# A change to a kernel

A Trainium2 kernel in Tile. Each change is traced through the code before it is run; then its result is given, and at the end why.

## The inputs

From the reference program:

~~~python
kernel_name = 'mk_adaln_d1_jaxref_r4_683526'
_drawn_inputs = setup_inputs
def setup_inputs(seed: int=0):
    np.random.seed(seed)
    _w = jnp.asarray
    def _L0_attn_setup():
        import jax, jax.numpy as jnp
        import numpy as np
        import math
        B, T, E = (1, 512, 256)
        H = 16
        D = E // H
        L = 64
        key = jax.random.key(seed)
        ks = jax.random.split(key, 7)
        s = lambda fan: 1.0 / math.sqrt(fan)
        return {'hidden_states': jax.random.normal(ks[0], (B, T, E), dtype=jnp.float32), 'Wq': jax.random.normal(ks[1], (E, E), dtype=jnp.float32) * s(E), 'Wk_down': jax.random.normal(ks[2], (L, E), dtype=jnp.float32) * s(E), 'Wv_down': jax.random.normal(ks[3], (L, E), dtype=jnp.float32) * s(E), 'q_to_latent': jax.random.normal(ks[4], (H, D, L), dtype=jnp.float32) * s(D), 'v_up': jax.random.normal(ks[5], (H, L, D), dtype=jnp.float32) * s(L), 'Wout': jax.random.normal(ks[6], (E, E), dtype=jnp.float32) * s(E)}
    _L0_attn_in = _L0_attn_setup()
    def _L0_ffn_setup():
        import jax, jax.numpy as jnp
        import numpy as np
        import math
        E = 16
        TOP_K = 2
        D = 256
        F = 1024
        SH = 512
        key = jax.random.key(seed)
        ks = jax.random.split(key, 10)
        s = lambda k, shape, fan: jax.random.normal(k, shape, jnp.float32) / np.sqrt(fan)
        return {'x': jax.random.normal(ks[0], (32, 64, D), jnp.float32), 'gate_w': s(ks[1], (E, D), D), 'up_w': s(ks[2], (E, F, D), D), 'up_b': s(ks[3], (E, F), D), 'gw': s(ks[4], (E, F, D), D), 'gb': s(ks[5], (E, F), D), 'down_w': s(ks[6], (E, D, F), F), 'down_b': s(ks[7], (E, D), F), 'sh_gate_w': s(ks[8], (SH, D), D), 'sh_up_w': s(ks[9], (SH, D), D), 'sh_down_w': s(jax.random.fold_in(key, 11), (D, SH), SH)}
    _L0_ffn_in = _L0_ffn_setup()
    _L0_c = _w((lambda *s: np.random.randn(*s).astype(np.float32) * 0.05)(8, 256))
    _L0_wmod = _w((lambda *s: np.random.randn(*s).astype(np.float32) * 0.05)(256, 6 * 256) * 256 ** (-0.5))
    _d = {'L0_attn_hidden_states': _L0_attn_in['hidden_states'], 'L0_attn_Wq': _L0_attn_in['Wq'], 'L0_attn_Wk_down': _L0_attn_in['Wk_down'], 'L0_attn_Wv_down': _L0_attn_in['Wv_down'], 'L0_attn_q_to_latent': _L0_attn_in['q_to_latent'], 'L0_attn_v_up': _L0_attn_in['v_up'], 'L0_attn_Wout': _L0_attn_in['Wout'], 'L0_ffn_gate_w': _L0_ffn_in['gate_w'], 'L0_ffn_up_w': _L0_ffn_in['up_w'], 'L0_ffn_up_b': _L0_ffn_in['up_b'], 'L0_ffn_gw': _L0_ffn_in['gw'], 'L0_ffn_gb': _L0_ffn_in['gb'], 'L0_ffn_down_w': _L0_ffn_in['down_w'], 'L0_ffn_down_b': _L0_ffn_in['down_b'], 'L0_ffn_sh_gate_w': _L0_ffn_in['sh_gate_w'], 'L0_ffn_sh_up_w': _L0_ffn_in['sh_up_w'], 'L0_ffn_sh_down_w': _L0_ffn_in['sh_down_w'], 'L0_c': _L0_c, 'L0_wmod': _L0_wmod}
    _x0 = _d['L0_attn_hidden_states']
    _d['L0_attn_hidden_states'] = jax.random.normal(jax.random.fold_in(jax.random.key(seed), 1), (8, 512, 256), dtype=_x0.dtype)
    del _x0
    return _d
def setup_inputs(seed=0):
    import zlib
    import numpy as np
    out = dict(_drawn_inputs(seed))
    spreads = {}
    factors = {'L0_ffn_up_b': 5.241, 'L0_ffn_gb': 5.091, 'L0_ffn_down_b': 6.25}
    for name, (base, spread) in spreads.items():
        noise = np.random.default_rng([zlib.crc32(name.encode()), seed]).standard_normal(out[name].shape)
        drawn = base * np.exp(spread * noise) if base else spread * noise
        out[name] = jnp.asarray(drawn.astype(out[name].dtype))
    for name, factor in factors.items():
        out[name] = (out[name] * factor).astype(out[name].dtype)
    return out
~~~

## The kernel

This version passes the check below. Parts that the changes do not touch are left out, as marked.

~~~python
from collections import deque
from contextlib import ExitStack
import numpy as np
import concourse.bass as bass
import concourse.tile as tile
from concourse import mybir
from concourse._compat import with_exitstack
from concourse.masks import make_identity
F32 = mybir.dt.float32
BF16 = mybir.dt.bfloat16
I32 = mybir.dt.int32
AF = mybir.ActivationFunctionType
ALU = mybir.AluOpType
AX = mybir.AxisListType
PSUM = bass.MemoryType.PSUM
DRAM = bass.MemoryType.DRAM
P = 128
B, T, D = 8, 512, 256
H, DH, L = 16, 16, 64
HS = 32
NG = 4
TT = T // P
NT = B * TT
KC = D // P
E, FF, CAP, SH = 16, 1024, 512, 512
NF = FF // P
NS = SH // P
# ... lines 28 to 33 stand in the diff
LN2_HI = 0.693359375
LN2_LO = -2.12194440e-4
EXP_C = [1.9875691500e-4, 1.3981999507e-3, 8.3334519073e-3, 4.1665795894e-2, 1.6666665459e-1, 5.0000001201e-1]
ROUND = 12582912.0
@with_exitstack
def block_kernel(ctx: ExitStack, tc: tile.TileContext, a: dict, out: bass.AP):
# ... lines 40 to 53 stand in the diff
    out_v = out.rearrange("(n p) d -> p n d", p=P)
    x_v = a["x"].rearrange("(n p) d -> p n d", p=P)
    x_all = const.tile([P, NT, D], F32, name="x_all")
# ... lines 57 to 63 stand in the diff
    neg_half = const.tile([P, TT], F32, name="neg_half")
    saT = const.tile([P, KC, B], F32, name="saT")
    caT = const.tile([P, KC, B], F32, name="caT")
    mv = const.tile([P, NT, 2], F32, name="mv")
    rstd = const.tile([P, NT], F32, name="rstd")
    mv2 = const.tile([P, NT, 2], F32, name="mv2")
    rstd2 = const.tile([P, NT], F32, name="rstd2")
    scores = const.tile([P, NT, E], F32, name="scores")
    pos_lo = const.tile([P, E, NT], F32, name="pos_lo")
    pos_hi = const.tile([P, E, NT], F32, name="pos_hi")
    ffn = ExitStack()
    h2p = ffn.enter_context(tc.tile_pool(name="h2p", bufs=1, side="right"))
    fp = ffn.enter_context(tc.tile_pool(name="ffp", bufs=1, side="right"))
    h2T = h2p.tile([P, KC, B * T], F32, name="h2T")
    wgate = h2p.tile([P, KC, E], F32, name="wgate")
# ... lines 79 to 82 left out
    wp = att.enter_context(tc.tile_pool(name="attw", bufs=1))
# ... lines 84 to 94 left out
    wq = wp.tile([P, KC, NG * P], F32, name="wq")
    nc.sync.dma_start(wq, a["wq"].rearrange("(k p) n -> p k n", p=P))
    wlat = wp.tile([P, NG * P], F32, name="wlat")
    nc.sync.dma_start(wlat, a["wlat"])
    wmod1 = fp.tile([P, 2, KC, 512], F32, name="wmod1", tag="mid")
# ... lines 100 to 102 left out
    wout = wp.tile([P, KC, D], F32, name="wout")
    nc.sync.dma_start(wout, a["wout"].rearrange("(k p) n -> p k n", p=P))
    for b in range(2, B):
        load_x(b)
    nc.sync.dma_start(wgate, a["wgate"].rearrange("(k p) n -> p k n", p=P))
    nc.sync.dma_start(shg, a["shg"].rearrange("(k p) n -> p k n", p=P))
    nc.sync.dma_start(shu, a["shu"].rearrange("(k p) n -> p k n", p=P))
    nc.sync.dma_start(shd, a["shd"].rearrange("(k p) n -> p k n", p=P))
    nc.gpsimd.memset(neg_half, -0.5)
# ... lines 112 to 118 stand in the diff
        nc.gpsimd.memset(m, 0.0)
    v = wp.tile([P, TT, H, HS], F32, name="v")
    nc.gpsimd.memset(v, 0.0)
    nc.gpsimd.memset(v[:, :, :, DH : DH + 1], 1.0)
    nc.gpsimd.memset(ones, 1.0)
    nc.gpsimd.affine_select(
        out=before, in_=ones, pattern=[[1, P]], compare_op=ALU.is_gt, fill=0.0, base=0, channel_multiplier=-1
    )
    nc.gpsimd.iota(iota, pattern=[[1, P]], base=0, channel_multiplier=0, allow_small_or_imprecise_dtypes=True)
    nc.gpsimd.iota(tok[:, :, 0], pattern=[[1, NT]], base=0, channel_multiplier=0, allow_small_or_imprecise_dtypes=True)
    nc.gpsimd.iota(tok[:, :, 1], pattern=[[0, NT]], base=0, channel_multiplier=1, allow_small_or_imprecise_dtypes=True)
    def stats(n, dst):
        st = ap.tile([P, 6], F32, name="st", tag="st", bufs=4)
        nc.vector.bn_stats(st, x_all[:, n, :])
        nc.vector.bn_aggr(dst[:, n, :], st)
    def inv_std(b, dst, src):
        n = slice(b * TT, (b + 1) * TT)
        nc.vector.tensor_scalar_add(dst[:, n], src[:, n, 1], EPS)
        nc.gpsimd.tensor_tensor(dst[:, n], dst[:, n], neg_half, ALU.pow)
# ... lines 138 to 141 left out
    nc.scalar.activation(sc, cT, AF.Tanh, scale=0.5)
# ... lines 143 to 178 left out
    class Shared:
        def __init__(self, b, early):
            self.b, self.early = b, early
        def begin(self):
            self.mid = fp.tile([P, NS, T], F32, name="mid", tag="mid")
            self.gb = fp.tile([P, D], F32, name="gb", tag="gb")
            nc.sync.dma_start(self.gb, mod_d[self.b, 3 * D : 4 * D].partition_broadcast(P))
        def product(self, ps, w, f):
            for c in range(KC):
                nc.tensor.matmul(
                    ps,
                    lhsT=w[:, c, f * P : (f + 1) * P],
                    rhs=h2T[:, c, self.b * T : (self.b + 1) * T],
# ... lines 192 to 194 left out
        def gate(self, f):
            if f == 0:
                flush()
                self.begin()
# ... lines 199 to 206 stand in the diff
                nc.scalar.activation(self.sg, pg, AF.Tanh, scale=0.5)
                nc.vector.scalar_tensor_tensor(self.sg, self.sg, 1.0, pg, ALU.add, ALU.mult)
            else:
                nc.scalar.activation(self.sg, pg, AF.Silu)
        def up(self, f):
            mid, sg = self.mid[:, f, :], self.sg
            if self.early:
                pu = bank("pu2")
# ... lines 215 to 221 stand in the diff
        def down(self, i):
            flush()
            i2, ii = divmod(i, 2)
            if ii == 0:
                self.py = bank("py2").rearrange("p (i d) -> p i d", d=D)
            for f in range(NS):
                nc.tensor.matmul(
                    self.py[:, ii, :],
# ... lines 230 to 234 left out
            if ii == 1:
                if self.early:
                    self.put(self.py, i2)
                else:
                    later.append(lambda py=self.py: self.put(py, i2))
        def put(self, py, i2):
            ysb = fp.tile([P, 2, D], F32, name="ysb", tag="ysb", bufs=2)
            nc.vector.tensor_tensor(ysb, py, self.gb.unsqueeze(1).to_broadcast([P, 2, D]), ALU.mult)
            n = self.b * TT + 2 * i2
            nc.gpsimd.tensor_tensor(ysb, ysb, x_all[:, n : n + 2, :], ALU.add)
            nc.sync.dma_start(out_v[:, n : n + 2, :], ysb)
        def units(self):
            for f in range(NS):
                yield 1.75, lambda f=f: self.gate(f)
                yield 1.75, lambda f=f: self.up(f)
            for i in range(TT):
                yield 1.75, lambda i=i: self.down(i)
    class Second:
# ... lines 253 to 259 stand in the diff
            nc.sync.dma_start(
# ... lines 261 to 279 stand in the diff
                nc.tensor.transpose(pt[:, i * P : (i + 1) * P], self.row[:, i, c * P : (c + 1) * P], ident)
            nc.scalar.copy(h2T[:, c, self.b * T : (self.b + 1) * T], pt)
        def score(self):
            n0 = self.b * TT
            pz = bank("pz")[:, 0 : TT * E].rearrange("p (i e) -> p i e", e=E)
# ... lines 285 to 293 left out
            nc.vector.tensor_scalar(scores[:, self.n, :], pz, 87.0, -87.0, ALU.min, ALU.max)
    def sigmoid(b0, nb):
        n = slice(b0 * TT, (b0 + nb) * TT)
        z = scores[:, n, :].rearrange("p n e -> p (n e)")
        def t(name, dt=F32):
            return fp.tile([P, 2 * TT * E], dt, name=name, tag=name)[:, 0 : nb * TT * E]
# ... lines 300 to 303 left out
        nc.vector.scalar_tensor_tensor(r, k, LN2_HI, z, ALU.mult, ALU.add)
        yield
        nc.vector.scalar_tensor_tensor(r, k, LN2_LO, r, ALU.mult, ALU.add)
        nc.vector.tensor_scalar_mul(p, r, -EXP_C[0])
        for i, c in enumerate([*EXP_C[1:], 1.0]):
            nc.vector.scalar_tensor_tensor(p, p, -c if i % 2 else c, r, ALU.add, ALU.mult)
            if i % 4 == 1:
                yield
        nc.vector.scalar_tensor_tensor(p, p, 1.0, two_k.bitcast(F32), ALU.add, ALU.mult)
        nc.vector.tensor_scalar_add(p, p, 1.0)
        nc.vector.reciprocal(z, p)
        nc.sync.dma_start(rows_v[:, n, D : D + E], scores[:, n, :])
        yield
    class Row:
        def __init__(self, b):
            self.b = b
        def xn(self, i):
# ... lines 321 to 327 stand in the diff
            if c == 0:
                self.hT = ap.tile([P, KC, T], F32, name="hT", bufs=1)
            pt = bank("pt")
            for i in range(TT):
                nc.tensor.transpose(pt[:, i * P : (i + 1) * P], self.x[:, i, c * P : (c + 1) * P], ident)
            nc.scalar.activation(
                self.hT[:, c, :], pt, AF.Identity, bias=saT[:, c, self.b : self.b + 1], scale=caT[:, c, self.b : self.b + 1]
            )
        def latents(self):
            self.lat = ap.tile([P, T], F32, name="lat", bufs=1)
            pl = bank("pl")
# ... lines 339 to 341 left out
        def value(self, i2):
            pv = bank("pv").rearrange("p (i h w) -> p i h w", h=H, w=DH)
            for ii in range(2):
                i = 2 * i2 + ii
                nc.tensor.matmul(
                    pv[:, ii, :, :].rearrange("p h w -> p (h w)"),
                    lhsT=self.lat[L : 2 * L, i * P : (i + 1) * P],
                    rhs=wlat[L : 2 * L, 0 : H * DH],
                    start=True,
                    stop=True,
# ... lines 352 to 364 stand in the diff
            nc.scalar.copy(self.hdT[:, c, :], pt)
        def residual(self, i2):
            py = bank("py").rearrange("p (i d) -> p i d", d=D)
            for ii in range(2):
                i = 2 * i2 + ii
                for c in range(KC):
                    nc.tensor.matmul(
                        py[:, ii, :],
                        lhsT=self.hdT[:, c, i * P : (i + 1) * P],
                        rhs=self.wo[:, c, :],
                        start=(c == 0),
                        stop=(c == KC - 1),
                    )
            n = self.b * TT + 2 * i2
            nc.vector.tensor_tensor(x_all[:, n : n + 2, :], py, x_all[:, n : n + 2, :], ALU.add)
            for k in range(2):
                stats(n + k, mv2)
    rows = [Row(b) for b in range(B)]
    class Step:
# ... lines 384 to 388 left out
        def strip(self, j):
            return slice(j * HS, (j + 1) * HS)
        def query(self):
            self.q = ap.tile([P, T], F32, name="q", bufs=4)
            pq = bank("pq")
# ... lines 394 to 402 left out
        def key(self):
            self.k = ap.tile([P, T], F32, name="k", bufs=4)
            pk = bank("pk")
            nc.tensor.matmul(
# ... lines 407 to 461 stand in the diff
            for c in cs:
                for j in range(NG):
                    nc.tensor.matmul(
                        self.po[self.strip(j), c * P : T],
                        lhsT=v[:, c, self.g * NG + j, :],
# ... lines 467 to 470 left out
            if cs[-1] == TT - 1:
                self.oT = ap.tile([P, T], F32, name="oT")
                nc.scalar.copy(self.oT, self.po)
        def divide(self):
# ... lines 475 to 481 stand in the diff
                )
            rec = ap.tile([P, TT, NG, 1], F32, name="rec")
            nc.vector.reciprocal(rec, pt[:, :, :, DH : DH + 1])
            nc.vector.tensor_tensor(
                heads[:, :, g * 4 * DH : (g + 1) * 4 * DH].rearrange("p i (j w) -> p i j w", w=DH),
                pt[:, :, :, 0:DH],
                rec.to_broadcast([P, TT, NG, DH]),
                ALU.mult,
            )
    steps = [Step(n) for n in range(B * NG)]
    seconds = [Second(b) for b in range(B)]
    shared = deque()
    SLOTS = 2 * TT + 1
    def plan(n):
        b, g = divmod(n, NG)
        todo = []
        def add(slot, us, fn):
            todo.append((slot, us, fn))
        if n < 0:
            add(0, 1.7, steps[1].query)
            add(0, 0.9, steps[1].key)
            for k in range(2):
# ... lines 504 to 510 stand in the diff
                add(0, 0.5, lambda c=c: rows[b + 1].turn_h(c))
# ... lines 512 to 561 stand in the diff
    for c in range(KC):
        rows[0].turn_h(c)
    rows[0].latents()
    steps[0].query()
    steps[0].key()
    late = deque()
    for n in range(-1, len(steps)):
        last = steps[n - 1] if n > 0 else None
        now = steps[n] if n >= 0 else None
        nxt = steps[n + 1] if n + 1 < len(steps) else None
        slots = laid_out(plan(n))
        def fill(k):
            for fn in slots[k]:
# ... lines 575 to 597 stand in the diff
    def work(k=1):
        for _ in range(k):
# ... lines 600 to 614 stand in the diff
    for fn in tail:
        fn()
        work()
    for _ in sigmoid(B - 2, 2):
        pass
    flush()
    att.close()
    ew = ctx.enter_context(tc.tile_pool(name="ew", bufs=2))
    ub = const.tile([P, E, NF], F32, name="ub")
    nc.sync.dma_start(ub, a["ub"])
    gbias = const.tile([P, E, NF], F32, name="gbias")
    nc.sync.dma_start(gbias, a["gb"])
    def load(e):
        up = ew.tile([P, KC, FF], F32, name="up")
        nc.sync.dma_start(up, a["up"][e].rearrange("(k p) f -> p k f", p=P))
        gw = ew.tile([P, KC, FF], F32, name="gw")
        nc.sync.dma_start(gw, a["gw"][e].rearrange("(k p) f -> p k f", p=P))
        dw = ew.tile([P, NF, D], F32, name="dw")
        nc.sync.dma_start(dw, a["dw"][e].rearrange("(k p) n -> p k n", p=P))
        db = ew.tile([P, D], F32, name="db")
        nc.sync.dma_start(db, a["db"][e].partition_broadcast(P))
        return up, gw, dw, db
    weights = {e: load(e) for e in range(2)}
    with tc.tile_pool(name="srch", bufs=2) as sp, tc.tile_pool(name="srch1", bufs=1) as s1:
        cand = s1.tile([P, E], I32, name="cand")
        nc.vector.memset(cand, 1 << 29)
        cand_f = cand.bitcast(F32)
        owed = 0.0
        for bit in range(29, -1, -1):
            ge = sp.tile([P, NT, E], F32, name="ge")
# ... lines 645 to 651 stand in the diff
            nc.vector.tensor_scalar(drop, cnt, CAP - 0.5, float(1 << bit), ALU.is_lt, ALU.mult)
            if bit > 0:
                nc.vector.scalar_tensor_tensor(cand, drop, 1 << (bit - 1), cand, ALU.bitwise_or, ALU.bitwise_xor)
            else:
# ... lines 656 to 659 left out
        sv = scores.rearrange("p n e -> p e n")
        th = cand_f.unsqueeze(2).to_broadcast([P, E, NT])
        gt = s1.tile([P, E, NT], F32, name="gt")
        nc.vector.tensor_tensor(gt, sv, th, ALU.is_gt)
        eq = s1.tile([P, E, NT], F32, name="eq")
        nc.vector.tensor_tensor(eq, sv, th, ALU.is_equal)
        seg = s1.tile([P, E, NT], F32, name="seg")
        nc.gpsimd.memset(seg, 1.0)
        nc.gpsimd.memset(seg[:, :, 0:1], 0.0)
        def flat(t):
            return t.rearrange("p e n -> p (e n)")
        def places(mask, name):
# ... lines 672 to 678 stand in the diff
            nc.vector.tensor_tensor_scan(flat(upto), flat(seg), flat(total), 0.0, ALU.mult, ALU.add)
            pos = s1.tile([P, E, NT], F32, name=f"pos_{name}")
            nc.vector.tensor_tensor(pos, inner, upto, ALU.add)
            nc.vector.tensor_tensor(pos, total, pos, ALU.subtract)
# ... lines 683 to 686 left out
        pos_e, _ = places(eq, "e")
        nc.vector.tensor_tensor(pos_e, pos_e, upto_g[:, :, NT - 1 : NT].to_broadcast([P, E, NT]), ALU.add)
        work()
        off = s1.tile([P, E, NT], F32, name="off")
        nc.vector.tensor_tensor(off, gt, eq, ALU.add)
        nc.vector.tensor_scalar(off, off, -4096.0, 4096.0, ALU.mult, ALU.add)
        nc.vector.tensor_tensor(pos_g, pos_g, gt, ALU.mult)
        nc.vector.tensor_tensor(pos_e, pos_e, eq, ALU.mult)
# ... lines 695 to 704 left out
    with ExitStack() as s:
        fx = s.enter_context(tc.tile_pool(name="fx", bufs=2))
        QT = NT // 4
        class Fetch:
# ... lines 709 to 713 left out
            def hot(self, k):
                e = self.e
                n = slice(k * QT, (k + 1) * QT)
                nc.vector.tensor_tensor(
                    self.at_q[:, n, :],
                    pos_lo[:, e, n].unsqueeze(2).to_broadcast([P, QT, P]),
                    iota.unsqueeze(1).to_broadcast([P, QT, P]),
                    ALU.is_equal,
                )
            def numbers(self):
# ... lines 724 to 733 left out
            def index(self):
                pi = bank("pi")[:, 0 : 2 * NJ].rearrange("p (k j) -> p k j", j=NJ)
                for n in range(NT):
                    nc.tensor.matmul(
                        pi.rearrange("p k j -> p (k j)"),
                        lhsT=self.at_q[:, n, :],
                        rhs=self.num[:, n, :, :].rearrange("p k j -> p (k j)"),
                        start=(n == 0),
                        stop=(n == NT - 1),
                    )
                part = fx.tile([P, 2, NJ], F32, name="part2")
                nc.vector.tensor_copy(part, pi)
                self.idx = fx.tile([P, NJ], I32, name="idx", bufs=4)
                nc.vector.scalar_tensor_tensor(
                    self.idx, part[:, 0, :], float(P), part[:, 1, :], ALU.mult, ALU.add
                )
            def gather(self):
                self.rows = fx.tile([P, NJ, ROW], F32, name="rows", bufs=3)
                for j in range(NJ):
                    nc.gpsimd.indirect_dma_start(
                        out=self.rows[:, j, :],
                        out_offset=None,
                        in_=rows_d[:, :],
                        in_offset=bass.IndirectOffsetOnAxis(ap=self.idx[:, j : j + 1], axis=0),
                    )
            def turn(self):
                self.xT = ep.tile([P, KC, CAP], F32, name="xT")
                for c in range(KC):
                    pt = bank("pxt")
                    for j in range(NJ):
                        nc.tensor.transpose(pt[:, j * P : (j + 1) * P], self.rows[:, j, c * P : (c + 1) * P], ident)
# ... lines 765 to 776 stand in the diff
                        stop=(c == KC - 1),
                    )
            sg = ep.tile([P, CAP], F32, name="esg")
            nc.scalar.activation(sg, pg, AF.Silu, bias=gbias[:, e, f : f + 1])
# ... lines 781 to 789 stand in the diff
                    nc.tensor.matmul(
                        py[:, jj, :],
                        lhsT=mid[:, f, j * P : (j + 1) * P],
                        rhs=dw[:, f, :],
                        start=(f == 0),
                        stop=(f == NF - 1),
                    )
            eo = ep.tile([P, 2, D], F32, name="eo", bufs=4)
            nc.vector.tensor_tensor(eo, py, db.unsqueeze(1).to_broadcast([P, 2, D]), ALU.add)
            for jj in range(2):
                j = 2 * j2 + jj
                nc.vector.scalar_tensor_tensor(
                    eo[:, jj, :],
                    eo[:, jj, :],
                    t.rows[:, j, D + e : D + e + 1],
                    t.rows[:, j, D + E : ROW],
# ... lines 806 to 808 left out
                nc.gpsimd.indirect_dma_start(
                    out=out[:, :],
                    out_offset=bass.IndirectOffsetOnAxis(ap=t.idx[:, j : j + 1], axis=0),
                    in_=eo[:, jj, :],
# ... lines 813 to 816 left out
        for k in range(4):
            fetches[0].hot(k)
            work()
        fetches[0].numbers()
        work()
        fetches[0].index()
        work()
        fetches[0].gather()
# ... lines 825 to 830 stand in the diff
            w, t = weights.pop(e), fetches[e]
# ... lines 832 to 846 stand in the diff
                down(e, w, j2, t, mid)
            del fetches[e]
def _strips(w):
    out = np.zeros((w.shape[0], H, HS), w.dtype)
    out[:, :, :DH] = w
    return out.reshape(w.shape[0], H * HS)
def kernel(**inputs):
# ... lines 854 to 858 left out
    laid = {
        "x": i["L0_attn_hidden_states"].reshape(B * T, D),
        "wq": _strips(i["L0_attn_Wq"].T.reshape(D, H, DH)),
        "wkv": np.concatenate([i["L0_attn_Wk_down"].T, i["L0_attn_Wv_down"].T], axis=1),
# ... lines 863 to 890 left out
~~~

## The check

Each version is built for the chip and then run in the instruction-level simulator with its race detector on. The run must end, and the outputs must be finite and agree with the reference within bounds. A version can fail by a data race, a semaphore race, a deadlock, NaN or inf, wrong values, a read of memory that it has not written, or a refusal by the build. The simulator fills memory that was never written with NaN and refuses most reads of bytes that still belong to an earlier tile. Tile gives a tile its slot at its first write; tiles of one tag take their slots in the order in which the code first writes them, while other ready work may be reordered; a deadlock over slots is found when the kernel is built.

## Change 1, to the kernel above

~~~diff
--- before.py
+++ after.py
@@ -28,6 +28,7 @@
 NJ = CAP // P
 ROW = D + E + D
 EARLY = 2
+SHARE = [(0, 0, 0, 0), *[(0, 1, 1, 2)] * 6, (0, 1, 3, 4)]
 EPS = 1e-5
 SCALE = 1.0 / 8.0
 LOG2E = 1.4426950408889634
@@ -40,14 +41,15 @@
     nc = tc.nc
     const = ctx.enter_context(tc.tile_pool(name="const", bufs=1))
     dram = ctx.enter_context(tc.tile_pool(name="dram", bufs=1, space=DRAM))
-    ps = ctx.enter_context(tc.tile_pool(name="ps", bufs=2, space=PSUM))
+    psum = ExitStack()
+    ps = psum.enter_context(tc.tile_pool(name="ps", bufs=2, space=PSUM))
     ctx.enter_context(tc.manual_schedule())
     def bank(name):
         return ps.tile([P, T], F32, name=name, tag="m")
-    def pair(name):
-        return ps.tile([P, 2, T], F32, name=name, tag="s")
-    def other(name):
-        return ps.tile([P, 2, T], F32, name=name, tag="t", bufs=1)
+    def bank_s(name):
+        return ps.tile([P, T], F32, name=name, tag="s", bufs=3)
+    def bank_t(name):
+        return ps.tile([P, T], F32, name=name, tag="t", bufs=3)
     rows_d = dram.tile([B * T, ROW], F32, name="rows_d")
     mod_d = dram.tile([B, 4 * D], F32, name="mod_d")
     rows_v = rows_d.rearrange("(n p) d -> p n d", p=P)
@@ -57,7 +59,7 @@
     ident = const.tile([P, P], F32, name="ident")
     ones = const.tile([P, P], F32, name="ones")
     before = const.tile([P, P], F32, name="before")
-    causal = const.tile([P, P], F32, name="causal")
+    causal = const.tile([P, T], F32, name="causal")
     iota = const.tile([P, P], F32, name="iota")
     tok = const.tile([P, NT, 2], F32, name="tok")
     strip_one = const.tile([P, 1], F32, name="strip_one")
@@ -112,7 +114,7 @@
     make_identity(nc, ident)
     nc.gpsimd.memset(causal, 0.0)
     nc.gpsimd.affine_select(
-        out=causal, in_=causal, pattern=[[-1, P]], compare_op=ALU.is_ge, fill=-1e30, base=0, channel_multiplier=1
+        out=causal[:, T - P : T], in_=causal[:, T - P : T], pattern=[[-1, P]], compare_op=ALU.is_ge, fill=-1e30, base=0, channel_multiplier=1
     )
     mx = [wp.tile([P, TT, P], F32, name=f"mx{i}", tag=f"mx{i}") for i in range(2)]
     for m in mx:
@@ -199,8 +201,7 @@
             if self.early:
                 pg = bank("pg2")
             else:
-                self.pgu = pair("pgu2")
-                pg = self.pgu[:, 0, :]
+                pg = bank_s("pg2")
             self.product(pg, shg, f)
             self.sg = fp.tile([P, T], F32, name="sg2", tag="sg2", bufs=2)
             if self.early:
@@ -215,7 +216,7 @@
                 self.product(pu, shu, f)
                 nc.vector.scalar_tensor_tensor(mid, sg, 0.5, pu, ALU.mult, ALU.mult)
             else:
-                pu = self.pgu[:, 1, :]
+                pu = bank_t("pu2")
                 self.product(pu, shu, f)
                 flush()
                 later.append(lambda: nc.vector.tensor_tensor(mid, pu, sg, ALU.mult))
@@ -253,7 +254,7 @@
         def __init__(self, b):
             self.b = b
             self.n = slice(b * TT, (b + 1) * TT)
-        def begin(self):
+        def fetch(self):
             b = self.b
             self.mod = fp.tile([P, 2 * D], F32, name="mod2", tag="mod2")
             nc.sync.dma_start(self.mod, mod_d[b, D : 3 * D].partition_broadcast(P))
@@ -261,19 +262,17 @@
                 rows_v[:, self.n, D + E : ROW],
                 mod_d[b, 3 * D : 4 * D].partition_broadcast(TT).partition_broadcast(P),
             )
-            inv_std(b, rstd2, mv2)
-        def norm(self):
-            self.row = fp.tile([P, TT, D], F32, name="row", tag="row")
-            for i in range(TT):
-                n = self.b * TT + i
-                nc.vector.tensor_scalar(
-                    self.row[:, i, :], x_all[:, n, :], mv2[:, n, 0:1], rstd2[:, n : n + 1], ALU.subtract, ALU.mult
-                )
-            for op, o in ((ALU.mult, D), (ALU.add, 0)):
-                nc.gpsimd.tensor_tensor(
-                    self.row, self.row, self.mod[:, o : o + D].unsqueeze(1).to_broadcast([P, TT, D]), op
-                )
-            nc.sync.dma_start(rows_v[:, self.n, 0:D], self.row)
+        def norm(self, i):
+            if i == 0:
+                self.row = fp.tile([P, TT, D], F32, name="row", tag="row")
+            n = self.b * TT + i
+            row = self.row[:, i, :]
+            nc.vector.scalar_tensor_tensor(
+                row, x_all[:, n, :], mv2[:, n, 0:1], self.mod[:, D : 2 * D], ALU.subtract, ALU.mult
+            )
+            nc.vector.scalar_tensor_tensor(row, row, rstd2[:, n : n + 1], self.mod[:, 0:D], ALU.mult, ALU.add)
+            if i == TT - 1:
+                nc.sync.dma_start(rows_v[:, self.n, 0:D], self.row)
         def turn(self, c):
             pt = bank("pt2")
             for i in range(TT):
@@ -321,7 +320,7 @@
             if i == 0:
                 self.x = ap.tile([P, TT, D], F32, name="xn", bufs=1)
             n = self.b * TT + i
-            nc.vector.tensor_scalar(
+            nc.gpsimd.tensor_scalar(
                 self.x[:, i, :], x_all[:, n, :], mv[:, n, 0:1], rstd[:, n : n + 1], ALU.subtract, ALU.mult
             )
         def turn_h(self, c):
@@ -352,13 +351,15 @@
                 )
             for ii in range(2):
                 nc.scalar.copy(v[:, 2 * i2 + ii, :, 0:DH], pv[:, ii, :, :])
+        def load_ga(self):
+            self.ga = ap.tile([P, D], F32, name="ga", bufs=1)
+            nc.sync.dma_start(self.ga, mod_d[self.b, 0:D].partition_broadcast(P))
+            self.wo = ap.tile([P, KC, D], F32, name="wo", bufs=1)
+        def gated(self, c):
+            nc.gpsimd.tensor_tensor(self.wo[:, c, :], wout[:, c, :], self.ga, ALU.mult)
         def turn_heads(self, c):
             if c == 0:
                 self.hdT = ap.tile([P, KC, T], F32, name="hdT", bufs=1)
-                ga = ap.tile([P, D], F32, name="ga", bufs=1)
-                nc.sync.dma_start(ga, mod_d[self.b, 0:D].partition_broadcast(P))
-                self.wo = ap.tile([P, KC, D], F32, name="wo", bufs=1)
-                nc.gpsimd.tensor_tensor(self.wo, wout, ga.unsqueeze(1).to_broadcast([P, KC, D]), ALU.mult)
             pt = bank("pht")
             for i in range(TT):
                 nc.tensor.transpose(pt[:, i * P : (i + 1) * P], self.heads[:, i, c * P : (c + 1) * P], ident)
@@ -407,55 +408,57 @@
                 pk, lhsT=wlat[0:L, self.g * P : (self.g + 1) * P], rhs=self.r.lat[0:L, :], start=True, stop=True
             )
             nc.scalar.activation(self.k, pk, AF.Identity, bias=strip_one)
-        def scores(self, half, i):
+        def scores(self, j, i):
             n = (i + 1) * P
-            sc_ps = pair("sc_ps")
-            for jj in range(2):
-                k = self.strip(2 * half + jj)
-                nc.tensor.matmul(
-                    sc_ps[:, jj, 0:n], lhsT=self.q[k, i * P : (i + 1) * P], rhs=self.k[k, 0:n], start=True, stop=True
-                )
+            sc_ps = bank_s("sc_ps")
+            k = self.strip(j)
+            nc.tensor.matmul(sc_ps[:, 0:n], lhsT=self.q[k, i * P : (i + 1) * P], rhs=self.k[k, 0:n], start=True, stop=True)
             return sc_ps
-        def maxima(self, sc_ps, half, i):
+        def maxima(self, sc_ps, j, i):
             n = (i + 1) * P
-            diag = sc_ps[:, :, i * P : n]
-            nc.vector.tensor_tensor(diag, diag, causal.unsqueeze(1).to_broadcast([P, 2, P]), ALU.add)
-            o = 2 * half * HS + DH
-            nc.vector.tensor_reduce(
-                self.m[:, i, o : o + HS + 1 : HS], sc_ps[:, :, 0:n], AX.X, ALU.max, negate=True
+            o = j * HS + DH
+            junk = ap.tile([P, T], F32, name="junk", bufs=1)
+            nc.vector.tensor_tensor_reduce(
+                junk[:, 0:n],
+                sc_ps[:, 0:n],
+                causal[:, T - n : T],
+                1.0,
+                -3.0e38,
+                ALU.add,
+                ALU.max,
+                self.m[:, i, o : o + 1],
             )
-        def fold(self, tiles):
-            pt = bank("pmx")
-            for i in tiles:
+        def fold(self):
+            pt = bank_s("pmx")
+            for i in range(TT):
                 nc.tensor.transpose(pt[:, i * P : (i + 1) * P], self.m[:, i, :], ident)
-            t = slice(tiles[0] * P, (tiles[-1] + 1) * P)
-            nc.vector.tensor_tensor(self.q[:, t], pt[:, t], self.q[:, t], ALU.add)
-        def scores_t(self, half, c):
+            nc.vector.tensor_tensor(self.q, self.q, pt, ALU.subtract)
+        def scores_t(self, j, c):
             n = T - c * P
-            st_ps = other("st_ps")
-            for jj in range(2):
-                k = self.strip(2 * half + jj)
-                nc.tensor.matmul(
-                    st_ps[:, jj, 0:n], lhsT=self.k[k, c * P : (c + 1) * P], rhs=self.q[k, c * P : T], start=True, stop=True
-                )
+            st_ps = bank_t("st_ps")
+            k = self.strip(j)
+            nc.tensor.matmul(
+                st_ps[:, 0:n], lhsT=self.k[k, c * P : (c + 1) * P], rhs=self.q[k, c * P : T], start=True, stop=True
+            )
             return st_ps
-        def exps(self, st_ps, half, c):
+        def exps(self, st_ps, j, c):
             n = T - c * P
-            if c == 0 and half == 0:
+            if c == 0 and j == 0:
                 self.p = {}
-            if half == 0:
+            if j == 0:
                 self.p[c] = ap.tile([P, NG, n], F32, name=f"p{c}", tag=f"p{c}", bufs=1)
-            p = self.p[c][:, 2 * half : 2 * half + 2, :]
-            nc.scalar.activation(p, st_ps[:, :, 0:n], AF.Exp, scale=SCALE)
-            nc.gpsimd.affine_select(
-                out=p[:, :, 0:P],
-                in_=p[:, :, 0:P],
-                pattern=[[0, 2], [1, P]],
-                compare_op=ALU.is_ge,
-                fill=0.0,
-                base=0,
-                channel_multiplier=-1,
-            )
+            nc.scalar.activation(self.p[c][:, j, :], st_ps[:, 0:n], AF.Exp, scale=SCALE)
+            if j % 2 == 1:
+                p = self.p[c][:, j - 1 : j + 1, 0:P]
+                nc.gpsimd.affine_select(
+                    out=p,
+                    in_=p,
+                    pattern=[[0, 2], [1, P]],
+                    compare_op=ALU.is_ge,
+                    fill=0.0,
+                    base=0,
+                    channel_multiplier=-1,
+                )
         def context(self, cs):
             if cs[0] == 0:
                 self.po = bank("po")
@@ -475,7 +478,7 @@
             if self.g == 0:
                 self.r.heads = ap.tile([P, TT, D], F32, name="heads", bufs=1)
             g, heads = self.g, self.r.heads
-            pt = bank("pot").rearrange("p (i j w) -> p i j w", j=NG, w=HS)
+            pt = bank_s("pot").rearrange("p (i j w) -> p i j w", j=NG, w=HS)
             for i in range(TT):
                 nc.tensor.transpose(
                     pt[:, i, :, :].rearrange("p j w -> p (j w)"), self.oT[:, i * P : (i + 1) * P], ident
@@ -504,7 +507,8 @@
                 add(0, 1.7, lambda k=k: modulate(k))
             add(0, 0.01, gates)
             for i in range(TT):
-                add(6, 0.0, lambda i=i: stats(TT + i, mv))
+                add(5 + i, 0.0, lambda i=i: stats(TT + i, mv))
+            add(8, 0.0, lambda: inv_std(1, rstd, mv))
             return todo
         if g == 2 and b + 1 < B:
             for c in range(KC):
@@ -512,50 +516,66 @@
             add(0, 1.7, rows[b + 1].latents)
         if n + 2 < len(steps):
             add(0, 1.7, steps[n + 2].query)
-            add(0, 0.9, steps[n + 2].key)
+            if g > 0:
+                add(0, 0.9, steps[n + 2].key)
+            else:
+                add(1, 1.8, lambda: (steps[n + 2].key(), rows[b].value(0)))
+                add(1, 0.9, lambda: rows[b].value(1))
         if g == 0:
-            for i2 in range(TT // 2):
-                add(1, 0.9, lambda i2=i2: rows[b].value(i2))
             if b > 0:
                 for c in range(KC):
-                    add(3, 0.5, lambda c=c: rows[b - 1].turn_heads(c))
+                    add(4, 0.5, lambda c=c: rows[b - 1].turn_heads(c))
                 for i2 in range(TT // 2):
-                    add(3, 1.7, lambda i2=i2: rows[b - 1].residual(i2))
-            if b + 1 < B:
-                add(8, 0.0, lambda: inv_std(b + 1, rstd, mv))
+                    add(4, 1.7, lambda i2=i2: rows[b - 1].residual(i2))
+                add(8, 0.01, lambda: inv_std(b - 1, rstd2, mv2))
+                add(5, 0.0, seconds[b - 1].fetch)
+        if g == 0 and b + 1 < B:
+            for i in range(TT):
+                add(4 + i, 0.0, lambda i=i: rows[b + 1].xn(i))
         if g == 1 and b > 0:
-            add(0, 0.01, seconds[b - 1].begin)
-            add(1, 0.01, seconds[b - 1].norm)
+            for i in range(TT):
+                add(i, 0.0, lambda i=i: seconds[b - 1].norm(i))
             for c in range(KC):
                 add(5, 0.5, lambda c=c: seconds[b - 1].turn(c))
             add(6, 1.8, seconds[b - 1].score)
-        if g == 1 and b + 1 < B:
-            for i in range(TT):
-                add(5 + i, 0.0, lambda i=i: rows[b + 1].xn(i))
+        if g == 2:
+            add(4, 0.0, rows[b].load_ga)
+        if g == 3:
+            for c in range(KC):
+                add(3 + 2 * c, 0.0, lambda c=c: rows[b].gated(c))
         if g == 3 and b + 2 < B:
             for i in range(TT):
                 add(2 * i + 1, 0.0, lambda i=i: stats((b + 2) * TT + i, mv))
+            add(8, 0.0, lambda: inv_std(b + 2, rstd, mv))
         if g == 2 and b % 2 == 0 and b > 0:
             s = sigmoid(b - 2, 2)
             for i in range(4):
                 add(2 * i + 1, 0.0, lambda: next(s))
         if g == 2 and 0 < b <= EARLY:
             shared.extend(Shared(b - 1, True).units())
-        for _ in range((0, 1, 1, 2)[g] if b < B - 1 else (0, 1, 3, 4)[g]):
+        for _ in range(SHARE[b][g]):
             if shared:
                 add(2, *shared.popleft())
         return todo
+    DVE_US = (1.65, 1.65, 1.39, 1.39, 1.12, 1.12, 0.85, 0.85)
+    OWN_US = (0.5, 3.0, 1.1, 1.5, 0.9, 0.7, 0.7, 0.5, 0.5)
     def laid_out(todo):
         slots = [[] for _ in range(SLOTS)]
-        total, done, floor = sum(us for _, us, _ in todo), 0.0, 0
-        queue = list(todo)
-        free = [t for t in queue if t[1] == 0.0]
-        for s, _, fn in free:
-            slots[s].append(fn)
-        for s, us, fn in (t for t in queue if t[1] > 0.0):
-            floor = max(floor, s, int(done / (total + 1e-9) * SLOTS))
-            slots[floor].append(fn)
-            done += us
+        total = sum(us for _, us, _ in todo) + sum(OWN_US)
+        due = [1.4] + [d for d in DVE_US]
+        room, done, floor = [], 0.0, 0
+        for k in range(SLOTS):
+            room.append(total * sum(due[: k + 1]) / sum(due) - sum(OWN_US[: k + 1]))
+        for s, us, fn in todo:
+            if us == 0.0:
+                slots[s].append(fn)
+        for s, us, fn in todo:
+            if us > 0.0:
+                floor = max(floor, s)
+                while floor < SLOTS - 1 and done + us / 2 > room[floor]:
+                    floor += 1
+                slots[floor].append(fn)
+                done += us
         return slots
     for i in range(TT):
         rows[0].xn(i)
@@ -575,23 +595,22 @@
                 fn()
         fill(0)
         if now is not None:
-            now.fold([0])
+            now.fold()
         if last is not None:
             last.context([0, 1])
         for k in range(2 * TT):
             c, half = divmod(k, 2)
-            sc_ps = nxt.scores(1 - half, TT - 1 - c) if nxt is not None else None
-            st_ps = now.scores_t(half, c) if now is not None else None
-            if sc_ps is not None:
-                nxt.maxima(sc_ps, 1 - half, TT - 1 - c)
-            if st_ps is not None:
-                now.exps(st_ps, half, c)
+            for jj in range(2):
+                if nxt is not None:
+                    j = 2 * (1 - half) + jj
+                    nxt.maxima(nxt.scores(j, TT - 1 - c), j, TT - 1 - c)
+                if now is not None:
+                    j = 2 * half + jj
+                    now.exps(now.scores_t(j, c), j, c)
             if last is not None and k == 0:
                 last.context([2, 3])
             if last is not None and k == 2:
                 last.divide()
-            if nxt is not None and k == 2 * TT - 1:
-                nxt.fold([1, 2, 3])
             fill(k + 1)
     for b in range(EARLY, B):
         late.extend(fn for _, fn in Shared(b, False).units())
@@ -600,15 +619,14 @@
             if late:
                 late.popleft()()
     z = seconds[B - 1]
+    z.fetch()
     tail = [
         lambda: steps[-1].context(list(range(TT))),
         steps[-1].divide,
         *[lambda c=c: rows[B - 1].turn_heads(c) for c in range(KC)],
         *[lambda i2=i2: rows[B - 1].residual(i2) for i2 in range(TT // 2)],
-        z.begin,
-        z.norm,
-        lambda: None,
-        lambda: None,
+        lambda: inv_std(B - 1, rstd2, mv2),
+        *[lambda i=i: z.norm(i) for i in range(TT)],
         *[lambda c=c: z.turn(c) for c in range(KC)],
         z.score,
     ]
@@ -645,7 +663,7 @@
             nc.vector.tensor_tensor(ge, scores, cand_f.unsqueeze(1).to_broadcast([P, NT, E]), ALU.is_ge)
             part = sp.tile([P, E], F32, name="part")
             nc.vector.tensor_reduce(part, ge.rearrange("p n e -> p e n"), AX.X, ALU.add)
-            cnt = other("cnt")[:, 0, 0:E]
+            cnt = bank_t("cnt")[:, 0:E]
             nc.tensor.matmul(cnt, lhsT=ones, rhs=part, start=True, stop=True)
             flush()
             drop = sp.tile([P, E], I32, name="drop")
@@ -672,7 +690,7 @@
             work()
             inner = bank(f"in_{name}").rearrange("p (e n) -> p e n", n=NT)
             nc.tensor.matmul(flat(inner), lhsT=before, rhs=flat(mask), start=True, stop=True)
-            total = other(f"tot_{name}")[:, 0, :].rearrange("p (e n) -> p e n", n=NT)
+            total = bank_t(f"tot_{name}").rearrange("p (e n) -> p e n", n=NT)
             nc.tensor.matmul(flat(total), lhsT=ones, rhs=flat(mask), start=True, stop=True)
             work(2)
             upto = s1.tile([P, E, NT], F32, name=f"upto_{name}")
@@ -765,12 +783,12 @@
                     nc.vector.tensor_copy(self.xT[:, c, :], pt)
         def up_gate(e, w, f, xT, mid):
             up, gw = w[0], w[1]
-            pgu = pair("epgu")
-            pg, pu = pgu[:, 0, :], pgu[:, 1, :]
-            for wt, ps in ((gw, pg), (up, pu)):
+            pg = ps.tile([P, CAP], F32, name="epg", tag="a", bufs=4)
+            pu = ps.tile([P, CAP], F32, name="epu", tag="a", bufs=4)
+            for wt, dst in ((gw, pg), (up, pu)):
                 for c in range(KC):
                     nc.tensor.matmul(
-                        ps,
+                        dst,
                         lhsT=wt[:, c, f * P : (f + 1) * P],
                         rhs=xT[:, c, :],
                         start=(c == 0),
@@ -781,9 +799,7 @@
             nc.vector.scalar_tensor_tensor(mid[:, f, :], pu, ub[:, e, f : f + 1], sg, ALU.add, ALU.mult)
         def down(e, w, j2, t, mid):
             dw, db = w[2], w[3]
-            if j2 == 0:
-                t.py = other("epy").rearrange("p i (k d) -> p i k d", d=D)
-            py = t.py[:, j2, :, :]
+            py = ps.tile([P, 2, D], F32, name="epy", tag="y")
             for jj in range(2):
                 j = 2 * j2 + jj
                 for f in range(NF):
@@ -825,6 +841,8 @@
         work(len(late))
         flush()
         ffn.close()
+        psum.close()
+        ps = s.enter_context(tc.tile_pool(name="pse", bufs=2, space=PSUM))
         ep = s.enter_context(tc.tile_pool(name="ex", bufs=2))
         fetches[0].turn()
         for e in range(E):
@@ -832,15 +850,18 @@
             if e + 1 < E and e > 0:
                 weights[e + 1] = load(e + 1)
             ahead = [fetches.setdefault(k, Fetch(k)) for k in ((1, 2) if e == 0 else (e + 2,)) if k < E]
-            parts = [fn for t in ahead for fn in (*[lambda k=k, t=t: t.hot(k) for k in range(4)], t.numbers)]
+            parts = [[] for _ in range(NF)]
+            for i, t2 in enumerate(ahead):
+                for k in range(4):
+                    parts[2 * i + k // (2 - i) if len(ahead) > 1 else k].append(lambda k=k, t2=t2: t2.hot(k))
+                at = NF - 4 if len(ahead) > 1 and i == 0 else NF - 1
+                parts[at - 1].append(t2.numbers)
+                parts[at].append(lambda t2=t2: (t2.index(), t2.gather()))
             mid = ep.tile([P, NF, CAP], F32, name="emid")
             for f in range(NF):
                 up_gate(e, w, f, t.xT, mid)
-                for fn in parts[f :: NF]:
+                for fn in parts[f]:
                     fn()
-            for k in ahead:
-                k.index()
-                k.gather()
             if e + 1 < E:
                 fetches[e + 1].turn()
             for j2 in range(NJ // 2):
~~~

### Trace

1. Inventory, in diff order.
- `SHARE` constant; PSUM pool moved to its own `ExitStack`; tags "s" and "t" become three one-bank slots each.
- `causal` widened to [P, T], its mask in the last 128 columns.
- Shared's `pg2` goes to `bank_s` and `pu2` to `bank_t`.
- `Second`: `begin` becomes `fetch`; `norm` runs per tile with two fused Vector ops.
- `xn` moves to GpSimd; `load_ga` and `gated` leave `turn_heads`.
- `scores`, `maxima`, `scores_t`, `exps` run per strip; `fold` runs once on the whole q; `junk` is added; `pot` and `pmx` use tag "s".
- Plan slots and `laid_out` change; main loop and tail follow.
- `cnt` and `tot_` use `bank_t`; experts get pool `pse` with tags "a", "y"; `parts` is rewritten.

2. PSUM count. Before: m 2, s 2x2, t 1x2 = 8 banks. After: m 2 + s 3 + t 3 = 8. Experts: "a" 4 x 2 KiB, "y" 2 x (2*256*4 = 2 KiB), and "m" 2 for `pxt` and `pi` = 8. This fits only once the first pool is gone; `psum.close()` precedes `ps = s.enter_context(...)`. `bank` is a closure over `ps`, so it then allocates from `pse`. `up_gate` renames its loop variable to `dst`, so `ps.tile` there is the pool. All late units run before, by `work(len(late))` and `flush()`.

3. Mask. `memset(causal, 0.0)` fills 512 columns, and the select writes 384:512. At i=0, n=128, the slice is 384:512, all mask. At i=2, n=384, it is 128:512, whose last 128 columns meet score columns 256:384, the diagonal. At i=3 it is the whole tile. Correct.

4. `tensor_tensor_reduce`: one PSUM input and one SBUF input, output `junk` in SBUF, accumulator [P,1] fp32 in `self.m`. The Trainium skill (PSUM page) allows one PSUM tensor input to a Vector instruction. The value is max(score + mask) from seed -3.0e38. `negate=True` is gone, so m is positive, and `fold` now computes q - pt. Lanes other than j*32+16 are zero from the memset, so q is unchanged there. Do the signs cancel? Yes. The argument order of the builder's call is not printed elsewhere; scalars then ops mirrors `tensor_tensor_scan`.

5. When is m read? At n=-1, steps[0] fills all 16 (j, i) entries: k=0 gives j=2,3 at i=3, k=1 gives j=0,1, and k=7 gives j=0,1 at i=0. At n=0 `fold` reads it before `scores_t`, while maxima of steps[1] go into the other `mx`. Raw q was needed only by `scores`, already issued. At n=31 `nxt` is None and `fold` still finds m complete. The whole q is folded once.

6. `exps`: j=0 comes first at even k, allocating p[c]; the select runs after j=1 on 0:2 and after j=3 on 2:4. At k=0 p0 is rewritten after `last.context([0, 1])`; p1 is first written at k=2, after that context too; p2 at k=4 and p3 at k=6 follow `context([2, 3])`. `po` holds one m slot between the contexts, and k=0 takes only s and t slots. Each s tile is read right after its product, so three slots cannot deadlock.

7. Does `xn` find its statistics? Plan(-1) puts stats(4..7) at slots 5..8, then `inv_std(1)` at slot 8, appended after stats(7). `xn` for row 1 comes at n=0, slots 4..7. For b=3, `xn` of row 4 needs inv_std(4), placed at b=2, g=3, slot 8, after stats at 1,3,5,7. The last, row 7 at b=6, was prepared at b=5, g=3. The single `xn` buffer's earlier reader, `turn_h(b)`, ran at b-1, g=2. GpSimd touches only SBUF here, so its PSUM ban is not met.

8. Value and latents. At g=0, `value` sits at slot 1 or later, and fill(1) follows `context([2, 3])` of the old row, so old v is not lost; the new v is complete before the next iteration's context. Costed items keep list order because `floor` never falls, so `turn_h`, `latents`, `query`, `key` stay ordered. lat of b is last read at g=1, replaced at g=2. `floor` stops at 8, so no item is dropped.

9. Second. `turn_heads` starts at slot 4 or later; `divide` for g=3 was emitted at k=2. Residual pieces write mv2, and `inv_std(b - 1, rstd2, mv2)` at 0.01 follows them in slot 8. `norm(0..3)` runs in g=1 slots 0..3, `turn` at 5. `fetch` at g=0 slot 5 fills `mod`; its older reader was the previous norm. Algebra: ((x-mean)*mod[D:2D])*rstd + mod[0:D] equals the old form to rounding. In the tail, `z.fetch()` comes after norm of row 6, and inv_std follows the residuals.

10. `ga` is loaded at g=2, `wo` written at g=3 slots 3 and 5, and read by residual at the next g=0 or in the tail. All eight rows take this path. The old wo reader, at g=0 of the same b, precedes the write.

11. Shared count: two early rows give 24 units; `SHARE` takes 3 at b=1 (the g=1 call finds nothing), 4 each for b=2..6, and up to 8 at b=7: 3+20 leaves 1, which is taken. In `places`, tag t may hold a pending `pu2`, `total` and a new `pu2`: three slots. `up` flushes the oldest, and units alternate gate/up, so `work(2)` holds at most one up. No cycle of slot waits.

12. Experts. At e=0, hot of fetch 1 lands at f=0,0,1,1, numbers at 3, index at 4; fetch 2 hot at 2..5, numbers at 6, index and gather at 7. The old order also overlapped both `at_q` tiles before either index (f=0 ran t1.hot(0) and t2.hot(3)), so two slots exist. `rows` has three: fetches 0, 1, 2; fetch 3 at e=1 follows `down` of 0. At e=14, `ahead` is empty.

13. Space: `causal` +1.5 KiB for the whole kernel, `junk` +2 KiB while attention lives. The totals need omitted tiles of `fx`, `att` and `fp`, so they cannot be formed; the search and fetch phases look well filled, and this is the remaining risk.

14. Weighing: nothing printed gives a race, unwritten read or wrong value. The riskiest new access is the single late fold of q; it is closed by `now.fold()` before any `scores_t` and by alternating `mx`. The forecast is a pass, with space and the reduce operand form as residual doubts.

Verdict before the run: it passes the check (chance of passing: 80 in 100).

### Result

The version passed the check. It also gave the right result on a Trainium2 chip.

## Why change 1 passed

A near version was refused by the build:

~~~text
ValueError: I-1108: Engine Pool is invalid for TensorScalarPtr instruction. Must be DVE. A scalar_tensor_tensor runs only on the Vector engine (DVE), and the compiler refuses the program. Use nc.vector.scalar_tensor_tensor
  line 601, in block_kernel: fill(0)
  line 600, in fill: fn()
  line 542, in <lambda>: add(i, 0.0, lambda i=i: seconds[b - 1].norm(i))
  line 271, in norm: nc.gpsimd.scalar_tensor_tensor(
~~~

From that version to this one (the hunks that bear on the fault; 9 others are left out):

~~~diff
--- before.py
+++ after.py
@@ -269,8 +268,8 @@
             n = self.b * TT + i
             row = self.row[:, i, :]
-            nc.gpsimd.scalar_tensor_tensor(
+            nc.vector.scalar_tensor_tensor(
                 row, x_all[:, n, :], mv2[:, n, 0:1], self.mod[:, D : 2 * D], ALU.subtract, ALU.mult
             )
-            nc.gpsimd.scalar_tensor_tensor(row, row, rstd2[:, n : n + 1], self.mod[:, 0:D], ALU.mult, ALU.add)
+            nc.vector.scalar_tensor_tensor(row, row, rstd2[:, n : n + 1], self.mod[:, 0:D], ALU.mult, ALU.add)
             if i == TT - 1:
                 nc.sync.dma_start(rows_v[:, self.n, 0:D], self.row)
~~~

The place easiest to break was the rewritten `norm`. The change replaces `tensor_scalar` plus two GpSimd `tensor_tensor` passes with two fused operations per tile, and both stand on `nc.vector.scalar_tensor_tensor`. The near version issued the same two lines as `nc.gpsimd.scalar_tensor_tensor`. Its build stopped with "Engine Pool is invalid for TensorScalarPtr instruction. Must be DVE", reached through `seconds[b - 1].norm(i)`. The deciding rule, that a `scalar_tensor_tensor` runs only on the Vector engine, comes from the message. The other new GpSimd arithmetic, `xn` with `tensor_scalar` and `gated` with `tensor_tensor`, built and passed, so the refusal is of that operation and not of GpSimd arithmetic in general.

The values hold because `((x - mean) * mod[D:2D]) * rstd + mod[0:D]` regroups the old product, `inv_std(b - 1, rstd2, mv2)` stands in slot 8 before the next step's `norm`, and `fetch` is placed in slot 5 of that earlier step.

Nine other hunks between the two versions are left out, and the near version stopped at the build, so nothing else in it was run. In the passing version m 2 + s 3 + t 3 makes 8 banks, and `psum.close()` precedes the experts' 4 + 2 + 2.

The trace in hindsight. The forecast was right. Steps 2, 5, 9 and 11 carried the pass: the bank counts, the single fold, the order of `inv_std` and `norm`, and the slots of tag t. The main gap is engine legality. Step 7 tested GpSimd's `xn` only against the PSUM ban, and step 9 checked the algebra of `norm` without asking which engine may run `scalar_tensor_tensor`, the point on which the near version fell.

Step 4 guessed the argument order of `tensor_tensor_reduce`. Step 5's "other `mx`" and step 12's two `at_q` slots rest on left-out lines, and step 13 had no space total. The pass settles that the operand form was accepted, that the values agree and that the space fits.

To carry over. When elementwise work is fused or moved between Vector and GpSimd, check that the exact operation is allowed on the engine named, besides its memory and values: here `tensor_scalar` was accepted on GpSimd while `scalar_tensor_tensor` was refused.
